# Expert weights cast once to bf16 in DRAM during attention, with bf16 loads moved from the Pool queue to the Activation queue

A Trainium2 kernel in raw Bass for eight cores, reviewed for correctness before it was run.

## The reference

~~~python
import numpy as np
import jax
import jax.numpy as jnp
def _softmax(x, axis=-1):
    return jax.nn.softmax(x, axis=axis)
def _gelu(x):
    return jax.nn.gelu(x, approximate=True)
def _silu(x):
    return jax.nn.silu(x)
def _sigmoid(x):
    return jax.nn.sigmoid(x)
def _layernorm(x, axis=-1, eps=1e-5):
    m = jnp.mean(x, axis=axis, keepdims=True)
    v = jnp.var(x, axis=axis, keepdims=True)
    return (x - m) / jnp.sqrt(v + eps)
def _scatter_add(tgt, idx, src, axis=0):
    return tgt.at[idx].add(src)
def _segment_sum(src, seg, n):
    return jax.ops.segment_sum(src, seg, n)
kernel_name = 'mk_seq_preln_d1_jaxref_1024_10f608'
def setup_inputs(seed: int = 0):
    np.random.seed(seed)
    _w = jnp.asarray
    def _L0_attn_setup():
        import jax, jax.numpy as jnp
        import numpy as np
        DIM = 1024
        HEADS = 16
        DHEAD = 64
        INNER = HEADS * DHEAD
        B, N = (1, 2048)
        ROPE_BASE = 10000.0
        LN_EPS = 1e-05
        def rope_tables(seq_len, d, dtype):
            theta = 1.0 / ROPE_BASE ** (jnp.arange(0, d, 2, dtype=dtype) / d)
            pos = jnp.arange(seq_len, dtype=dtype)
            freqs = pos[:, None] * theta[None, :]
            emb = jnp.concatenate([freqs, freqs], axis=-1)
            return (jnp.cos(emb), jnp.sin(emb))
        def apply_rotary(x, cos, sin):
            x1, x2 = (x[..., ::2], x[..., 1::2])
            x_rot = jnp.stack([-x2, x1], axis=-1).reshape(x.shape)
            return x * cos + x_rot * sin
        key = jax.random.key(seed)
        ks = jax.random.split(key, 6)
        x = jax.random.normal(ks[0], (B, N, DIM), dtype=jnp.float32)
        gamma = jnp.ones((DIM,), dtype=jnp.float32)
        Wq = jax.random.normal(ks[1], (DIM, INNER), dtype=jnp.float32) * 0.02
        Wkv = jax.random.normal(ks[2], (DIM, 2 * INNER), dtype=jnp.float32) * 0.02
        W_bilinear = jnp.eye(DHEAD, dtype=jnp.float32)[None] + jax.random.normal(ks[3], (HEADS, DHEAD, DHEAD), dtype=jnp.float32) * 0.02
        Wo = jax.random.normal(ks[4], (INNER, DIM), dtype=jnp.float32) * 0.02
        return {'x': x, 'gamma': gamma, 'Wq': Wq, 'Wkv': Wkv, 'W_bilinear': W_bilinear, 'Wo': Wo}
    _L0_attn_in = _L0_attn_setup()
    def _L0_ffn_setup():
        import jax, jax.numpy as jnp
        import numpy as np
        B, S, D, H, E, K = (4, 1024, 1024, 2048, 8, 2)
        key = jax.random.key(seed)
        ks = jax.random.split(key, 5)
        s = 0.02
        return {'x': jax.random.normal(ks[0], (B, S, D), jnp.float32), 'W1': jax.random.normal(ks[1], (E, H, D), jnp.float32) * s, 'b1': jnp.zeros((E, H), jnp.float32), 'W2': jax.random.normal(ks[2], (E, D, H), jnp.float32) * s, 'b2': jnp.zeros((E, D), jnp.float32), 'Wg': jax.random.normal(ks[3], (E, D), jnp.float32) * s, 'bg': jnp.zeros((E,), jnp.float32)}
    _L0_ffn_in = _L0_ffn_setup()
    _d = {
        "L0_attn_x": _L0_attn_in["x"],
        "L0_attn_gamma": _L0_attn_in["gamma"],
        "L0_attn_Wq": _L0_attn_in["Wq"],
        "L0_attn_Wkv": _L0_attn_in["Wkv"],
        "L0_attn_W_bilinear": _L0_attn_in["W_bilinear"],
        "L0_attn_Wo": _L0_attn_in["Wo"],
        "L0_ffn_W1": _L0_ffn_in["W1"],
        "L0_ffn_b1": _L0_ffn_in["b1"],
        "L0_ffn_W2": _L0_ffn_in["W2"],
        "L0_ffn_b2": _L0_ffn_in["b2"],
        "L0_ffn_Wg": _L0_ffn_in["Wg"],
        "L0_ffn_bg": _L0_ffn_in["bg"],
    }
    _x0 = _d["L0_attn_x"]
    _d["L0_attn_x"] = jax.random.normal(jax.random.fold_in(jax.random.key(seed), 1), (4, 4096, 1024), dtype=_x0.dtype)
    del _x0
    return _d
def reference(L0_attn_x, L0_attn_gamma, L0_attn_Wq, L0_attn_Wkv, L0_attn_W_bilinear, L0_attn_Wo, L0_ffn_W1, L0_ffn_b1, L0_ffn_W2, L0_ffn_b2, L0_ffn_Wg, L0_ffn_bg):
    def _L0_attn_ref(x, gamma, Wq, Wkv, W_bilinear, Wo):
        import jax, jax.numpy as jnp
        import numpy as np
        DIM = 1024
        HEADS = 16
        DHEAD = 64
        INNER = HEADS * DHEAD
        B, N = (1, 2048)
        ROPE_BASE = 10000.0
        LN_EPS = 1e-05
        def rope_tables(seq_len, d, dtype):
            theta = 1.0 / ROPE_BASE ** (jnp.arange(0, d, 2, dtype=dtype) / d)
            pos = jnp.arange(seq_len, dtype=dtype)
            freqs = pos[:, None] * theta[None, :]
            emb = jnp.concatenate([freqs, freqs], axis=-1)
            return (jnp.cos(emb), jnp.sin(emb))
        def apply_rotary(x, cos, sin):
            x1, x2 = (x[..., ::2], x[..., 1::2])
            x_rot = jnp.stack([-x2, x1], axis=-1).reshape(x.shape)
            return x * cos + x_rot * sin
        b, n, _ = x.shape
        mu = jnp.mean(x, axis=-1, keepdims=True)
        var = jnp.var(x, axis=-1, keepdims=True)
        xn = (x - mu) / jnp.sqrt(var + LN_EPS) * gamma
        q = xn @ Wq
        kv = xn @ Wkv
        k, v = jnp.split(kv, 2, axis=-1)
        def to_heads(t):
            return t.reshape(b, n, HEADS, DHEAD).transpose(0, 2, 1, 3)
        q, k, v = map(to_heads, (q, k, v))
        cos, sin = rope_tables(n, DHEAD, x.dtype)
        q = apply_rotary(q, cos, sin) * DHEAD ** (-0.5)
        k = apply_rotary(k, cos, sin)
        kt = jnp.einsum('bhnd,hde->bhne', k, W_bilinear)
        sim = jnp.einsum('bhid,bhjd->bhij', q, kt)
        attn = jax.nn.softmax(sim, axis=-1)
        out = jnp.einsum('bhij,bhjd->bhid', attn, v)
        out = out.transpose(0, 2, 1, 3).reshape(b, n, INNER)
        return out @ Wo
    def _L0_ffn_ref(x, W1, b1, W2, b2, Wg, bg):
        import jax, jax.numpy as jnp
        import numpy as np
        B, S, D, H, E, K = (4, 1024, 1024, 2048, 8, 2)
        b, s, d = x.shape
        xt = x.reshape(-1, d)
        gate_logits = xt @ Wg.T + bg
        w, idx = jax.lax.top_k(gate_logits, K)
        w = jax.nn.softmax(w, axis=1)
        h = jax.nn.relu(jnp.einsum('td,ehd->eth', xt, W1) + b1[:, None, :])
        y = jnp.einsum('eth,eoh->eto', h, W2) + b2[:, None, :]
        comb = (jax.nn.one_hot(idx, E, dtype=xt.dtype) * w[..., None]).sum(axis=1)
        out = jnp.einsum('eto,te->to', y, comb)
        return out.reshape(b, s, d)
    x = L0_attn_x
    x = x + _L0_attn_ref(_layernorm(x, axis=-1), L0_attn_gamma, L0_attn_Wq, L0_attn_Wkv, L0_attn_W_bilinear, L0_attn_Wo)
    x = x + _L0_ffn_ref(_layernorm(x, axis=-1), L0_ffn_W1, L0_ffn_b1, L0_ffn_W2, L0_ffn_b2, L0_ffn_Wg, L0_ffn_bg)
    return x
~~~

## The kernel before

This version passed the check below.

Parts that the change does not touch are left out, as marked.

~~~python
import itertools
import numpy as np
import ml_dtypes
from contextlib import ExitStack
import concourse.bass as bass
import concourse.mybir as mybir
from concourse.bass_utils import run_bass_kernel_spmd
F32 = mybir.dt.float32
BF16 = mybir.dt.bfloat16
U32 = mybir.dt.uint32
AF = mybir.ActivationFunctionType
ALU = mybir.AluOpType
AX = mybir.AxisListType
SEQ = 4096
OWN = 2048
D = 1024
H = 16
DH = 64
NPAIR = 8
HID = 2048
NEXP = 8
EPS = 1e-5
SHIFT = 40.0
CAP = 640
NJ = CAP // 128
HC = CAP // 2
NY = 4
XW = D + 8
NP = 7
VT = 384
NR = 6
KB = 1024
GUESS = 1593424000.0
SBUF_BYTES = 207 * 1024
class Arena:
    def __init__(self, nc, st):
        self.words = SBUF_BYTES // 4
        self.t = st.enter_context(nc.sbuf_tensor("arena", [128, self.words], F32))
        self.off = 0
        self.marks = []
    def _alloc(self, bytes_pp):
# ... lines 42 to 44 left out
        return off
    def f32(self, cols, rows=128):
        off = self._alloc(cols * 4)
        return self.t[0:rows, off // 4: off // 4 + cols]
    def bf16(self, cols, rows=128):
        off = self._alloc(cols * 2 + (cols * 2) % 4)
        nw = (cols * 2 + 3) // 4
        return self.t[0:rows, off // 4: off // 4 + nw].bitcast(BF16)[:, 0:cols]
    def u32(self, cols):
        return self.f32(cols).bitcast(U32)
    def mark(self):
        self.marks.append(self.off)
    def reset(self):
        self.off = self.marks.pop()
class Sems:
    def __init__(self, nc, st):
        self.nc, self.st, self.of = nc, st, {}
    def __getitem__(self, name):
        if name not in self.of:
            self.of[name] = self.st.enter_context(self.nc.semaphore("s_" + name))
        return self.of[name]
def build_nc():
    nc = bass.Bass("TRN2", target_bir_lowering=False)
    dt = nc.dram_tensor
    x_roll = dt("x_roll", [SEQ, D], F32, kind="ExternalInput").ap()
    gamma = dt("gamma", [128, 8], F32, kind="ExternalInput").ap()
    wq = dt("wq", [D, D], F32, kind="ExternalInput").ap()
    wkv = dt("wkv", [D, 2 * D], F32, kind="ExternalInput").ap()
    wbt2 = dt("wbt2", [128, H * DH], F32, kind="ExternalInput").ap()
    wo = dt("wo", [128, 8 * D], F32, kind="ExternalInput").ap()
    w1t = dt("w1t", [NEXP, 128, 8 * HID], F32, kind="ExternalInput").ap()
    w2t = dt("w2t", [NEXP, 128, 16 * D], F32, kind="ExternalInput").ap()
    b1c = dt("b1c", [128, NEXP * (HID // 128)], F32, kind="ExternalInput").ap()
    b2 = dt("b2", [NEXP, D], F32, kind="ExternalInput").ap()
    wgt = dt("wgt", [128, 8 * NEXP], F32, kind="ExternalInput").ap()
    bg = dt("bg", [1, NEXP], F32, kind="ExternalInput").ap()
    costab = dt("costab", [128, SEQ], BF16, kind="ExternalInput").ap()
    sintab = dt("sintab", [128, SEQ], BF16, kind="ExternalInput").ap()
    identb = dt("identb", [128, 128], BF16, kind="ExternalInput").ap()
    ones128b = dt("ones128b", [128, 128], BF16, kind="ExternalInput").ap()
    onesrow_f = dt("onesrow_f", [1, 128], F32, kind="ExternalInput").ap()
    identf = dt("identf", [128, 128], F32, kind="ExternalInput").ap()
    iotas = dt("iotas", [128, 40], F32, kind="ExternalInput").ap()
    toks = dt("toks", [128, 16], U32, kind="ExternalInput").ap()
    blank = dt("blank", [CAP, XW // 2], F32, kind="ExternalInput").ap()
    trib = dt("trib", [128, 128], BF16, kind="ExternalInput").ap()
    xbuf = dt("xbuf", [NEXP * OWN, XW // 2], F32).ap()
    aod = dt("aod", [7, 128, OWN], BF16).ap()
    out = dt("out", [OWN + CAP, D], F32, kind="ExternalOutput").ap()
    with ExitStack() as st:
        S = Sems(nc, st)
        A = Arena(nc, st)
        PB = st.enter_context(nc.psum_tensor("PB", [128, 4096], F32))
        pb = [PB[:, i * 512:(i + 1) * 512] for i in range(8)]
        pbT = PB[:, 3584:4096].bitcast(BF16)
        pbV = [PB[:, 0:512].bitcast(BF16), PB[:, 512:1024].bitcast(BF16)]
        c_ident = A.bf16(128)
        c_ones128b = A.bf16(128)
        c_onesrow = A.f32(128, rows=1)
        c_wbt = A.bf16(H * DH)
        c_b1 = A.f32(NEXP * (HID // 128))
        c_wg = A.bf16(8 * NEXP)
        c_bg = A.f32(NEXP)
        c_identf = A.f32(128)
        c_iota = A.f32(40)
        c_tok = A.u32(16)
        c_tri = A.bf16(128)
        c_gamma = A.f32(8)
        c_eps = A.f32(1)
        c_eps2 = A.f32(1)
        s_bias = A.f32(NPAIR)
        s_nm = A.f32(4)
        s_bv = A.f32(16, rows=1)
        n_st = [A.f32(12) for _ in range(4)]
        n_mv = [A.f32(4) for _ in range(4)]
# ... lines 120 to 180 left out
        A.off = base + 99 * KB
        f_w1 = [A.bf16(8 * HID), None]
        A.off = base + 49 * KB
        f_w2 = [A.bf16(16 * D), None]
        A.off = base + 135 * KB
        f_w1[1] = A.bf16(8 * HID)
        f_w2[1] = A.bf16(16 * D)
        A.off = p_off
        n_xn = [A.bf16(D) for _ in range(4)]
# ... lines 190 to 201 left out
        BEHIND, LAST = 7, 40
# ... lines 203 to 287 left out
        UNITS = len(unit_no)
# ... lines 289 to 299 left out
        FILLED = [off for off in range(6, 128) if off % 32 not in (1, 2, 3)]
        FILLED_END = [off for off in range(18, 128) if off % 32 not in (1, 2, 3)]
        COST = {"o": 1.0, "l": 1.0, "x": 0.7, "g": 0.4, "w": 1.0, "p": 2.0, "e": 0.2, "a": 0.2}
# ... lines 303 to 315 left out
        def group_of(q):
            return (q + 1) // 2
        def piece_pe(e, q, kind, i, piece, last):
            if kind in "rswea":
                return
# ... lines 321 to 369 left out
            if last:
                r.then_inc(S["fu"], 1)
        def weights_dve(e, q):
            gam = c_gamma.unsqueeze(2).broadcast_to((128, 8, 128))
# ... lines 374 to 384 left out
        def unit_dve(e, q, kind, i):
# ... lines 386 to 392 left out
            bank = pb[6 + u % 2]
            e.wait_ge(S["fu"], u + 1)
            if kind in "kq":
                n = raw_no[q, kind, i]
# ... lines 397 to 404 left out
            elif kind == "v":
                g = group_of(q)
                if g >= 2 and i in (0, 8):
                    e.wait_ge(S["av"], 128 * (2 * g - 2))
                if g == 1 and i == 0:
                    e.wait_ge(S["ap"], 32)
# ... lines 411 to 413 left out
            elif kind == "b":
# ... lines 415 to 418 left out
                if q:
                    e.wait_ge(S["fu"], unit_no[q - 1, "n", 2] + 1)
                e.tensor_tensor(out=a_sqq[i], in0=a_qT[q % 2][:, toks], in1=a_qT[q % 2][:, toks],
                                op=ALU.mult).then_inc(S["sqq"], 1)
            elif kind == "n":
                if q:
                    e.wait_ge(S["fu"], unit_no[q - 1, "t", 0] + 1)
                e.tensor_reduce(s_nm[:, i:i + 1], bank, axis=AX.X, op=ALU.max).then_inc(S["fe"], 1)
                if i == last_n[q]:
# ... lines 428 to 434 left out
        def turn_dve(e, q, kind, i, toks):
# ... lines 436 to 442 left out
            if kind == "r":
# ... lines 444 to 448 left out
                if i >= 4:
                    e.wait_ge(S["fu"], unit_no[q, "n", 0] + 1)
                elif q:
                    e.wait_ge(S["fu"], unit_no[q - 1, "n", 1] + 1)
                e.tensor_tensor(out=a_sqk[i % 4], in0=a_kT[q % 2][:, toks],
                                in1=a_kT[q % 2][:, toks], op=ALU.mult).then_inc(S["sqk"], 1)
            else:
                if 4 * q + i >= 2:
                    pq, pi = (4 * q + i - 2) // 4, (4 * q + i - 2) % 4
                    e.wait_ge(S["fu"], unit_no[pq, "b", pi] + 1)
                e.tensor_tensor(out=a_qr[i % 2], in0=a_t1[n % 3], in1=a_sw[n % 3],
                                op=ALU.add).then_inc(S["qr"], 1)
# ... lines 461 to 537 left out
        def end_unit_dve(e, kind, i):
# ... lines 539 to 550 left out
            if kind == "o":
                m, oh = i // 2, i % 2
                half = r_x[m % NR][:, oh * 512:(oh + 1) * 512]
                if oh == 0:
                    e.wait_ge(S[f"rx{m % NR}"], 16 * (m // NR + 1))
                e.wait_ge(S["fu"], u + 1)
                e.tensor_tensor(out=half, in0=half, in1=bank, op=ALU.add).then_inc(S["fe"], 1)
            elif kind == "l":
                m, oh = i // 2, i % 2
                half = r_x[m % NR][:, oh * 512:(oh + 1) * 512]
                emptied(e, 8, "o", i)
                e.wait_ge(S["fu"], u + 1)
                e.tensor_tensor(out=half, in0=half, in1=bank, op=ALU.add).then_inc(S["fe"], 1)
                emptied(e, 8, "l", i)
# ... lines 565 to 573 left out
            elif kind == "g":
                sl = slice(i * 8, (i + 1) * 8)
                e.wait_ge(S["fu"], u + 1)
                e.tensor_tensor(out=f_lg[:, sl], in0=bank[:, 0:8], in1=c_bg,
                                op=ALU.add).then_inc(S["fe"], 1)
# ... lines 579 to 584 left out
            else:
                if i == 3:
                    weigh_dve(e, i)
                e.wait_ge(S["fu"], u + 1)
                if i == 3:
                    e.tensor_reduce(f_cnt[:, 0:1], bank[:, 32:40], axis=AX.X,
# ... lines 591 to 680 left out
        def turned_act(e, m):
            u = unit_no[8, "x", m]
            e.wait_ge(S["fu"], u + 1)
            if m >= 2:
                e.wait_ge(S["fu"], unit_no[8, "g", m - 2] + 1)
            e.activation(out=f_tT[m % 2], in_=pb[6 + u % 2].bitcast(BF16),
                         func=AF.Copy).then_inc(S["fx"], 1)
# ... lines 688 to 718 left out
        NX = 9
# ... lines 720 to 839 left out
                e.dma_start(out=n_x[t % NX], in_=x_roll[t * 128:(t + 1) * 128, :]).then_inc(
                    S[f"x{t % NX}"], 16)
        def begin_pool(e):
            for t in range(LAST):
                for kind, i in units_with(t):
                    if kind in "kq":
                        swap_dma(e, 0, kind, i)
        def const_act(e):
            e.dma_start(out=c_ident, in_=identb[:]).then_inc(S["c_ident"], 16)
            e.dma_start(out=c_gamma, in_=gamma[:]).then_inc(S["cs"], 16)
            e.dma_start(out=c_ones128b, in_=ones128b[:]).then_inc(S["cs"], 16)
            e.dma_start(out=c_onesrow, in_=onesrow_f[:]).then_inc(S["cs"], 16)
            e.dma_start(out=c_identf, in_=identf[:]).then_inc(S["cs"], 16)
            e.dma_start(out=c_bg, in_=bg[:].broadcast_to((128, NEXP))).then_inc(S["cs"], 16)
            e.dma_start(out=c_b1, in_=b1c[:]).then_inc(S["cs"], 16)
            e.dma_start(out=c_iota, in_=iotas[:]).then_inc(S["cs"], 16)
            e.dma_start(out=c_tok, in_=toks[:]).then_inc(S["cs"], 16)
            e.dma_start(out=c_tri, in_=trib[:]).then_inc(S["cs"], 16)
            e.dma_start(out=a_cos, in_=costab[:]).then_inc(S["tcos"], 16)
            e.dma_start(out=a_sin, in_=sintab[:]).then_inc(S["tsin"], 16)
        NCS = 9
        def weights_pool(e, q):
            if q:
                e.wait_ge(S["fu"], unit_no[q - 1, "q", 3] + 1)
            e.dma_start(out=a_wq.rearrange("p (d f) -> p d f", d=8),
                        in_=wq[:, q * 128:(q + 1) * 128].rearrange(
                            "(d p) f -> p d f", p=128)).then_inc(S["wq"], 16)
            if q:
                e.wait_ge(S["fu"], unit_no[q - 1, "k", 7] + 1)
            e.dma_start(out=a_wk.rearrange("p (d f) -> p d f", d=8),
                        in_=wkv[:, q * 128:(q + 1) * 128].rearrange(
                            "(d p) f -> p d f", p=128)).then_inc(S["wk"], 16)
            g = group_of(q)
            if q % 2 and q < 7 or q == 0:
                if g >= 2:
                    e.wait_ge(S["fu"], unit_no[2 * g - 2, "v", 15] + 1)
                elif g == 1:
                    e.wait_ge(S["v0"], 16)
                e.dma_start(out=a_wv.rearrange("p (d f) -> p d f", d=8),
                            in_=wkv[:, D + g * 256:D + (g + 1) * 256].rearrange(
                                "(d p) f -> p d f", p=128)).then_inc(S["wv"], 16)
        def late(j):
            return 5 + j * 28 // 31
        def scores_pe(e, n):
            p, qc, js = n // 128, n // 32 % 4, n % 32
            if n >= 2:
                e.wait_ge(S["exp"], n - 1)
            if n % 128 == 0:
                e.wait_ge(S["fe"], unit_no[p, "b", 3] + 1)
                e.wait_ge(S["kt"], 8 * p + 8)
# ... lines 890 to 895 left out
        def values_pe(e, n):
# ... lines 897 to 902 left out
            for hp in range(2):
# ... lines 904 to 906 left out
                r = e.matmul(pb[4 + hp], a_v[p // 2 % 2][:, v0:v0 + 128],
                             a_p[n % NP][:, hp * 512:(hp + 1) * 512],
                             start=(js == 0), stop=(js == 31))
            r.then_inc(S["av"], 1)
        def values_at(s):
            for c in (s // 32 - 1, s // 32):
# ... lines 913 to 946 left out
        def after_step(steps):
            todo = [[] for _ in range(128 + 10)]
            for off in range(128):
                for kind, i, piece, last in steps[off]:
                    if last and kind == "x":
                        todo[off + 1].append(("x", i))
                    if last and kind == "g" and i % 4 == 3:
                        todo[off + 9].append(("p", i // 4))
            return todo[:128], [a for later in todo[128:] for a in later]
        def attn_act(e):
# ... lines 957 to 959 left out
            for n in range(1024):
                p = n // 128
                if n % 128 == 0:
                    e.wait_ge(S["fe"], unit_no[p, "z", 0] + 1)
                e.wait_ge(S["sim"], n + 1)
                if n >= NP:
                    e.wait_ge(S["av"], n - NP + 1)
                e.activation(out=a_p[n % NP], in_=PB[:, (n % 2) * 1024:(n % 2 + 1) * 1024],
                             func=AF.Exp, bias=s_bias[:, p:p + 1]).then_inc(S["exp"], 1)
                if p == 7:
                    for kind, i in after[n % 128]:
                        (turned_act if kind == "x" else weight_act)(e, i)
            for kind, i in late_ones:
                (turned_act if kind == "x" else weight_act)(e, i)
            e.wait_ge(S["av"], 1024)
            e.wait_ge(S["quo"], 31)
            e.activation(out=a_rec[64:128, :], in_=pb[5][0:64, :], func=AF.Copy).then_inc(
                S["aex"], 1)
            e.activation(out=a_av[0:64, :], in_=pb[4][0:64, :], func=AF.Copy).then_inc(
                S["aex"], 1)
            e.activation(out=a_av[64:128, :], in_=pb[5][64:128, :], func=AF.Copy).then_inc(
                S["aex"], 1)
            for kind, i, piece, last in left:
                if last and kind == "x":
                    turned_act(e, i)
                if last and kind == "g" and i % 4 == 3:
                    weight_act(e, i // 4)
        def divide_at(c):
            return (1, 7, 12, 17, 22) if c < 28 else (1, 3, 4, 5, 6)
        def divide_dve(e, c, k):
            p, qc = c // 4, c % 4
            if k == 0:
                e.wait_ge(S["av"], 32 * (c + 1))
                if c:
                    e.wait_ge(S["quo"], c)
                if c == 31:
                    e.tensor_copy(a_rec[0:64, :], pb[4][64:128, :]).then_inc(S["aev"], 2)
                    return
                e.tensor_copy(a_rec[0:64, :], pb[4][64:128, :])
                e.tensor_copy(a_av[0:64, :], pb[4][0:64, :]).then_inc(S["aev"], 1)
                e.tensor_copy(a_rec[64:128, :], pb[5][0:64, :])
                e.tensor_copy(a_av[64:128, :], pb[5][64:128, :]).then_inc(S["aev"], 1)
                return
            part = slice((k - 1) * 128, k * 128)
            e.wait_ge(S["aev"], 2 * c + 2)
            if c == 31:
                e.wait_ge(S["aex"], 3 if k == 4 else 1)
            e.reciprocal(a_rec[:, part], a_rec[:, part]).then_inc(S["rec"], 1)
            if k < 4:
                return
            if c >= 27:
                dst = a_aoT[:, p * OWN + qc * 512:p * OWN + (qc + 1) * 512]
                if c == 27:
                    e.wait_ge(S["fu"], unit_no[7, "z", 0] + 1)
            else:
                dst = a_ao[c % 2]
                if c >= 2:
                    e.wait_ge(S[f"ao{c % 2}"], 16 * (c // 2))
            e.wait_ge(S["rec"], 4 * c + 4)
            e.tensor_tensor(out=dst, in0=a_av, in1=a_rec, op=ALU.mult).then_inc(S["quo"], 1)
        def attn_dve(e):
            for p in range(NPAIR):
                if p < 7:
                    weights_dve(e, p + 1)
                else:
                    e.wait_ge(S["fu"], unit_no[7, "z", 0] + 1)
                    e.tensor_copy(f_tail[:, :, 0].bitcast(U32), c_tok).then_inc(S["gtok"], 1)
                steps, left = filling(p)
                for off in range(128):
                    n = p * 128 + off
                    c = n // 32 - 1
                    if c >= 0 and n % 32 in divide_at(c):
                        divide_dve(e, c, divide_at(c).index(n % 32))
                    for kind, i, piece, last in steps[off]:
                        if last and p < 7:
                            unit_dve(e, p + 1, kind, i)
                        elif last:
                            end_unit_dve(e, kind, i)
            rest = [(kind, i) for kind, i, piece, last in left if last]
            early = [k for k, (kind, i) in enumerate(rest) if kind == "l" and i >= 24][0]
            for kind, i in rest[:early]:
# ... lines 1041 to 1045 left out
        def attn_sp(e):
            for p in range(7):
                steps, left = filling(p)
                for off in range(128):
                    n = p * 128 + off
                    if n >= 32 and n % 32 == 25:
                        c = n // 32 - 1
                        e.wait_ge(S["quo"], c + 1)
                        e.dma_start(out=aod[c // 4][:, c % 4 * 512:(c % 4 + 1) * 512],
                                    in_=a_ao[c % 2]).then_inc(S[f"ao{c % 2}"], 16)
                    for kind, i, piece, last in steps[off]:
                        if last and kind in "kq":
                            swap_dma(e, p + 1, kind, i)
                        if last and p == 6 and kind == "k" and i == 7:
                            e.wait_ge(S["ao0"], 16 * 12)
                            e.wait_ge(S["ao1"], 16 * 12)
# ... lines 1062 to 1066 left out
            e.dma_start(out=a_aoT[:, 6 * OWN:6 * OWN + 3 * 512],
                        in_=aod[6][:, 0:3 * 512]).then_inc(S["aol"], 16)
            e.wait_ge(S["fu"], unit_no[7, "z", 0] + 1)
            for m in range(NR):
                e.dma_start(out=r_x[m], in_=x_roll[m * 128:(m + 1) * 128, :]).then_inc(
                    S[f"rx{m}"], 16)
            for m in range(16):
                emptied(e, 8, "l", 2 * m + 1)
                e.dma_start(out=out[m * 128:(m + 1) * 128, :], in_=r_x[m % NR]).then_inc(
                    S[f"ow{m % NR}"], 16)
                if m + NR < 16:
                    e.wait_ge(S["lap"], m + 1)
                    e.wait_ge(S[f"ow{m % NR}"], 16 * (m // NR + 1))
                    e.dma_start(out=r_x[m % NR], in_=x_roll[(m + NR) * 128:(m + NR + 1) * 128, :]
                                ).then_inc(S[f"rx{m % NR}"], 16)
        def stored(e):
            for b in range(NR):
                e.wait_ge(S[f"ow{b}"], 16 * ((16 + NR - 1 - b) // NR))
        def end_pool(e):
            e.wait_ge(S["fu"], unit_no[7, "n", 1] + 1)
            e.dma_start(out=r_wo, in_=wo[:]).then_inc(S["wo"], 16)
            e.wait_ge(S["av"], 7 * 128)
            e.wait_ge(S["aol"], 16 * 7)
            e.wait_ge(S["rx5"], 16)
            e.dma_start(out=f_w1[0], in_=w1t[0]).then_inc(S["wa1"], 16)
            e.wait_ge(S["fill"], 16 * NEXP)
            e.wait_ge(S["gtok"], 1)
            for g in range(4):
                if g == 2:
                    e.wait_ge(S["av"], 1024)
                    e.dma_start(out=f_w2[0], in_=w2t[0]).then_inc(S["wa2"], 16)
                e.wait_ge(S["lap"], 4 * (g + 1))
                e.wait_ge(S["gw"], 4 * (g + 1))
                e.wait_ge(S["gdu"], 2 * (g + 1))
                for m in range(4 * g, 4 * g + 4):
                    for k in range(2):
                        e.indirect_dma_start(
                            out=xbuf[:], out_offset=bass.IndirectOffsetOnAxis(
                                ap=f_du[k][:, m:m + 1], axis=0),
                            in_=xr_w[:, m * XW // 2:(m + 1) * XW // 2],
                            in_offset=None).then_inc(S["sc"], 16)
        with nc.Block("attn") as blk:
            def sp(e):
                begin_sp(e)
                attn_sp(e)
            def pool(e):
                e.dma_start(out=c_wbt, in_=wbt2[:]).then_inc(S["wbt"], 16)
                weights_pool(e, 0)
                e.dma_start(out=c_wg, in_=wgt[:]).then_inc(S["cwg"], 16)
                begin_pool(e)
                for q in range(1, NPAIR):
                    weights_pool(e, q)
                    e.wait_ge(S["fu"], unit_no[q - 1, "n", 1] + 1)
                    for ex in ((q,) if q < 7 else (7, 0)):
                        e.dma_start(out=xbuf[ex * OWN:ex * OWN + CAP, :],
                                    in_=blank[:]).then_inc(S["fill"], 16)
                end_pool(e)
            def act(e):
                begin_act(e)
                attn_act(e)
            def pe(e):
                begin_pe(e)
                attn_pe(e)
            def dve(e):
                begin_dve(e)
                attn_dve(e)
            blk.sync(sp)
            blk.gpsimd(pool)
            blk.scalar(act)
            blk.tensor(pe)
            blk.vector(dve)
        A.off = base
        f_xT = A.bf16(8 * CAP)
        f_hT = A.bf16(16 * CAP)
        f_y = [A.f32(D) for _ in range(NY)]
        f_b2 = [[None, None], [None, A.f32(512)]]
        assert A.off <= base + 49 * KB
        A.off = base + 81 * KB
        f_rows = A.f32(NJ * XW // 2)
        f_rowb = f_rows.bitcast(BF16).rearrange("p (j f) -> p j f", f=XW)
        f_rowt = f_rows.rearrange("p (j f) -> p j f", f=XW // 2)[:, :, D // 2:D // 2 + 4]
        f_b2[0] = [A.f32(512) for _ in range(2)]
        f_b2[1][0] = A.f32(512)
        f_tok = [A.u32(NJ) for _ in range(2)]
        f_wsel = [A.f32(NJ) for _ in range(2)]
        f_wtmp = A.f32(NJ)
        assert A.off <= base + 99 * KB
        A.off = base
# ... lines 1155 to 1162 left out
        g_b2 = [A.f32(D) for _ in range(2)]
        g_t = A.f32(D)
        assert A.off <= SBUF_BYTES, A.off
        def slots_sp(e):
            e.wait_ge(S["sc"], 16 * 32)
            for ex in range(NEXP):
                if ex:
                    e.wait_ge(S["xtr"], NJ * ex)
                    e.wait_ge(S["wsel"], ex)
                e.dma_start(out=f_rows.rearrange("p (j f) -> p j f", f=XW // 2),
                            in_=xbuf[ex * OWN:ex * OWN + CAP, :].rearrange(
                                "(j p) f -> p j f", p=128)).then_inc(S["rows"], 16)
                if ex >= 2:
                    e.wait_ge(S["ya"], 2 * NJ * (ex - 1))
                for oh in range(2):
                    e.dma_start(out=f_b2[ex % 2][oh],
                                in_=b2[ex:ex + 1, oh * 512:(oh + 1) * 512].broadcast_to(
                                    (128, 512))).then_inc(S[f"b2{ex % 2}"], 16)
        def uses(b, n):
            return (n + NY - 1 - b) // NY
        def slots_pool(e):
            e.wait_ge(S["fu"], UNITS)
            e.wait_ge(S["sc"], 16 * 32)
            e.wait_ge(S["rows"], 32)
            e.dma_start(out=f_w1[1], in_=w1t[1]).then_inc(S["wb1"], 16)
            e.dma_start(out=f_w2[1], in_=w2t[1]).then_inc(S["wb2"], 16)
            for ex in range(NEXP):
                if ex + 2 < NEXP:
                    e.wait_ge(S["hmm"], 32 * (ex + 1))
                    e.dma_start(out=f_w1[ex % 2], in_=w1t[ex + 2]).then_inc(
                        S["wa1" if ex % 2 == 0 else "wb1"], 16)
                for j in range(NJ):
                    k = ex * NJ + j
                    e.wait_ge(S["yb"], k + 1)
                    if j == 0:
                        for b in range(NY):
                            e.wait_ge(S[f"ysc{b}"], 16 * uses(b, k))
                        if ex == 0:
                            stored(e)
                    e.indirect_dma_start(
                        out=out[:], out_offset=bass.IndirectOffsetOnAxis(
                            ap=f_tok[ex % 2][:, j:j + 1], axis=0),
                        in_=f_y[k % NY], in_offset=None,
                        compute_op=ALU.add).then_inc(S[f"ysc{k % NY}"], 16)
                if ex + 2 < NEXP:
                    e.wait_ge(S["ymm"], 2 * NJ * (ex + 1))
                    e.dma_start(out=f_w2[ex % 2], in_=w2t[ex + 2]).then_inc(
                        S["wa2" if ex % 2 == 0 else "wb2"], 16)
            for b in range(NY):
                e.wait_ge(S[f"ysc{b}"], 16 * uses(b, NEXP * NJ))
        def turn_slots_pe(e, ex, j):
            k = ex * NJ + j
            if j == 0:
                e.wait_ge(S["rows"], 16 * (ex + 1))
            if k >= 2:
                e.wait_ge(S["xev"], k - 1)
            for d in range(8):
                r = e.transpose(pbV[k % 2][:, d * 128:(d + 1) * 128],
                                f_rowb[:, j, d * 128:(d + 1) * 128], c_ident)
            r.then_inc(S["xtr"], 1)
        def turn_slots_act(e, ex, j):
            k = ex * NJ + j
            e.wait_ge(S["xtr"], k + 1)
            if j == 0 and ex:
                e.wait_ge(S["hmm"], 32 * ex)
            e.activation(out=f_xT.rearrange("p (d c) -> p d c", d=8)[
                :, :, j * 128:(j + 1) * 128],
                in_=pbV[k % 2].rearrange("p (d c) -> p d c", d=8),
                func=AF.Copy).then_inc(S["xev"], 1)
        def slots_act(e):
            stored(e)
            for j in range(NJ):
                turn_slots_act(e, 0, j)
            for ex in range(NEXP):
                for g in range(2):
                    for hf in range(16):
                        n = (ex * 2 + g) * 16 + hf
                        e.wait_ge(S["hmm"], n + 1)
                        if hf == 0 and ex:
                            e.wait_ge(S["ymm"], 2 * NJ * ex)
                        e.activation(out=f_hT[:, hf * CAP + g * HC:hf * CAP + (g + 1) * HC],
                                     in_=pb[n % 4][:, 0:HC], func=AF.Relu,
                                     bias=c_b1[:, ex * 16 + hf:ex * 16 + hf + 1]).then_inc(
                                         S["h"], 1)
                for j in range(NJ if ex + 1 < NEXP else 0):
                    turn_slots_act(e, ex + 1, j)
        def slots_pe(e):
            emptied(e, 8, "p", 3)
            for j in range(NJ):
                turn_slots_pe(e, 0, j)
            for ex in range(NEXP):
                wsem = "wb" if ex % 2 else "wa"
                e.wait_ge(S[wsem + "1"], 16 * (ex // 2 + 1))
                e.wait_ge(S["xev"], NJ * (ex + 1))
                for g in range(2):
                    for hf in range(16):
                        n = (ex * 2 + g) * 16 + hf
                        if n >= 4:
                            e.wait_ge(S["h"], n - 3)
                        for d in range(8):
                            r = e.matmul(
                                pb[n % 4][:, 0:HC],
                                f_w1[ex % 2][:, d * HID + hf * 128:d * HID + (hf + 1) * 128],
                                f_xT[:, d * CAP + g * HC:d * CAP + (g + 1) * HC],
                                start=(d == 0), stop=(d == 7))
                        r.then_inc(S["hmm"], 1)
                e.wait_ge(S[wsem + "2"], 16 * (ex // 2 + 1))
                for j in range(NJ):
                    e.wait_ge(S["h"], ex * 32 + (16 if (j + 1) * 128 <= HC else 32))
                    for oh in range(2):
                        k = (ex * NJ + j) * 2 + oh
                        if k >= 4:
                            e.wait_ge(S["ya"], k - 3)
                        for hf in range(16):
                            r = e.matmul(
                                pb[4 + k % 4],
                                f_hT[:, hf * CAP + j * 128:hf * CAP + (j + 1) * 128],
                                f_w2[ex % 2][:, hf * D + oh * 512:hf * D + (oh + 1) * 512],
                                start=(hf == 0), stop=(hf == 15))
                        r.then_inc(S["ymm"], 1)
                    if ex + 1 < NEXP:
                        if j == 1:
# ... lines 1285 to 1289 left out
        def slots_dve(e):
            stored(e)
            for ex in range(NEXP):
                e.wait_ge(S["rows"], 16 * (ex + 1))
                if ex >= 2:
                    for b in range(NY):
                        e.wait_ge(S[f"ysc{b}"], 16 * uses(b, NJ * (ex - 1)))
                e.tensor_copy(f_tok[ex % 2], f_rowt[:, :, 0].bitcast(U32)).then_inc(S["tok"], 1)
                e.scalar_tensor_tensor(out=f_wtmp, in0=f_rowt[:, :, 1], scalar=float(ex),
# ... lines 1299 to 1303 left out
                e.wait_ge(S[f"b2{ex % 2}"], 32 * (ex // 2 + 1))
                for j in range(NJ):
                    t = ex * NJ + j
                    if t >= NY:
                        e.wait_ge(S[f"ysc{t % NY}"], 16 * (t // NY))
                    for oh in range(2):
                        k = t * 2 + oh
                        e.wait_ge(S["ymm"], k + 1)
                        e.tensor_tensor(out=f_y[t % NY][:, oh * 512:(oh + 1) * 512],
                                        in0=f_b2[ex % 2][oh],
# ... lines 1314 to 1319 left out
        def dense_sp(e):
            stored(e)
            e.wait_ge(S["fu"], UNITS)
            for m in range(16):
                e.dma_start(out=g_res[m], in_=out[m * 128:(m + 1) * 128, :]).then_inc(
# ... lines 1325 to 1337 left out
        def dense_pool(e):
            e.wait_ge(S["sc"], 16 * 32)
            for ex in range(1, NEXP):
                e.wait_ge(S["dh"], ex * 64)
                e.dma_start(out=f_w1[0], in_=w1t[ex]).then_inc(S["dw1"], 16)
                e.wait_ge(S["dyev"], ex * 32)
                e.dma_start(out=f_w2[0], in_=w2t[ex]).then_inc(S["dw2"], 16)
        def dense_act(e):
            for ex in range(NEXP):
                for tc in range(4):
                    for hf in range(16):
                        n = (ex * 4 + tc) * 16 + hf
                        e.wait_ge(S["dhmm"], n + 1)
                        if hf == 0 and n:
                            e.wait_ge(S["dymm"], (ex * 4 + tc) * 8)
                        e.activation(out=g_hT[:, hf * 512:(hf + 1) * 512], in_=pb[hf % 4],
                                     func=AF.Relu,
                                     bias=c_b1[:, ex * 16 + hf:ex * 16 + hf + 1]).then_inc(
                                         S["dh"], 1)
        def dense_pe(e):
            emptied(e, 8, "p", 3)
            e.wait_ge(S["sc"], 16 * 32)
            for m in range(16):
                if m:
# ... lines 1362 to 1366 left out
            for ex in range(NEXP):
                if ex:
                    e.wait_ge(S["dw1"], 16 * ex)
                else:
                    e.wait_ge(S["wa1"], 16)
                for tc in range(4):
                    for hf in range(16):
# ... lines 1374 to 1388 left out
                    elif tc == 0:
                        e.wait_ge(S["wa2"], 16)
                    for m4 in range(4):
                        m = tc * 4 + m4
# ... lines 1393 to 1481 left out
def _host_constants():
# ... lines 1483 to 1491 left out
    return dict(costab=bf(cosfm), sintab=bf(sinfm), identb=bf(identb),
# ... lines 1493 to 1495 left out
                iotas=np.tile(np.concatenate([np.arange(8), np.tile(np.arange(8) * OWN, 4)])[
# ... lines 1497 to 1506 left out
def make_in_maps(L0_attn_x, L0_attn_gamma, L0_attn_Wq, L0_attn_Wkv, L0_attn_W_bilinear,
                 L0_attn_Wo, L0_ffn_W1, L0_ffn_b1, L0_ffn_W2, L0_ffn_b2, L0_ffn_Wg,
                 L0_ffn_bg):
    C = np.ascontiguousarray
    x = np.asarray(L0_attn_x, dtype=np.float32)
    consts = _host_constants()
    A = np.asarray(L0_attn_W_bilinear, np.float32).transpose(0, 2, 1)
# ... lines 1514 to 1551 left out
_NC_CACHE = {}
# ... lines 1553 to 1564 left out
~~~

## The change

The expert weights `w1t` and `w2t` are converted from float32 to bf16 copies, `w1h` and `w2h`, in DRAM. The conversion is 128 Pool-queue DMAs, one every seven attention steps, threaded between the Pool queue's weight loads and blank fills. The slot path then reads half the bytes per expert and issues those loads from the Activation queue, except the first `f_w1[0]` load, which stays on the Pool queue. In the slot path the Pool queue is left with the indirect accumulates.

~~~diff
--- before.py
+++ after.py
@@ -89,8 +89,10 @@
     blank = dt("blank", [CAP, XW // 2], F32, kind="ExternalInput").ap()
     trib = dt("trib", [128, 128], BF16, kind="ExternalInput").ap()
     xbuf = dt("xbuf", [NEXP * OWN, XW // 2], F32).ap()
     aod = dt("aod", [7, 128, OWN], BF16).ap()
+    w1h = dt("w1h", [NEXP, 128, 8 * HID], BF16).ap()
+    w2h = dt("w2h", [NEXP, 128, 16 * D], BF16).ap()
     out = dt("out", [OWN + CAP, D], F32, kind="ExternalOutput").ap()
     with ExitStack() as st:
         S = Sems(nc, st)
         A = Arena(nc, st)
@@ -857,15 +859,26 @@
             e.dma_start(out=c_tri, in_=trib[:]).then_inc(S["cs"], 16)
             e.dma_start(out=a_cos, in_=costab[:]).then_inc(S["tcos"], 16)
             e.dma_start(out=a_sin, in_=sintab[:]).then_inc(S["tsin"], 16)
         NCS = 9
+        def cast_pool(e, p, first, last):
+            for k in range(16 * NEXP):
+                s = 7 * k + 3
+                if p * 128 + first <= s < p * 128 + last:
+                    ex, src, dst = (k // 16, w1t, w1h) if k % 16 < 8 else (k // 16, w2t, w2h)
+                    cols = slice(k % 8 * 2048, (k % 8 + 1) * 2048)
+                    e.wait_ge(S["av"], s)
+                    e.dma_start(out=dst[ex][:, cols], in_=src[ex][:, cols]).then_inc(
+                        S["cast"], 16)
         def weights_pool(e, q):
             if q:
+                cast_pool(e, q - 1, 0, 28)
                 e.wait_ge(S["fu"], unit_no[q - 1, "q", 3] + 1)
             e.dma_start(out=a_wq.rearrange("p (d f) -> p d f", d=8),
                         in_=wq[:, q * 128:(q + 1) * 128].rearrange(
                             "(d p) f -> p d f", p=128)).then_inc(S["wq"], 16)
             if q:
+                cast_pool(e, q - 1, 28, 108)
                 e.wait_ge(S["fu"], unit_no[q - 1, "k", 7] + 1)
             e.dma_start(out=a_wk.rearrange("p (d f) -> p d f", d=8),
                         in_=wkv[:, q * 128:(q + 1) * 128].rearrange(
                             "(d p) f -> p d f", p=128)).then_inc(S["wk"], 16)
@@ -978,8 +991,10 @@
             e.activation(out=a_av[0:64, :], in_=pb[4][0:64, :], func=AF.Copy).then_inc(
                 S["aex"], 1)
             e.activation(out=a_av[64:128, :], in_=pb[5][64:128, :], func=AF.Copy).then_inc(
                 S["aex"], 1)
+            e.wait_ge(S["cast"], 16 * 16 * NEXP)
+            e.dma_start(out=f_w2[0], in_=w2h[0]).then_inc(S["wa2"], 16)
             for kind, i, piece, last in left:
                 if last and kind == "x":
                     turned_act(e, i)
                 if last and kind == "g" and i % 4 == 3:
@@ -1087,15 +1102,13 @@
             e.dma_start(out=r_wo, in_=wo[:]).then_inc(S["wo"], 16)
             e.wait_ge(S["av"], 7 * 128)
             e.wait_ge(S["aol"], 16 * 7)
             e.wait_ge(S["rx5"], 16)
-            e.dma_start(out=f_w1[0], in_=w1t[0]).then_inc(S["wa1"], 16)
+            e.wait_ge(S["cast"], 16 * 16 * NEXP)
+            e.dma_start(out=f_w1[0], in_=w1h[0]).then_inc(S["wa1"], 16)
             e.wait_ge(S["fill"], 16 * NEXP)
             e.wait_ge(S["gtok"], 1)
             for g in range(4):
-                if g == 2:
-                    e.wait_ge(S["av"], 1024)
-                    e.dma_start(out=f_w2[0], in_=w2t[0]).then_inc(S["wa2"], 16)
                 e.wait_ge(S["lap"], 4 * (g + 1))
                 e.wait_ge(S["gw"], 4 * (g + 1))
                 e.wait_ge(S["gdu"], 2 * (g + 1))
                 for m in range(4 * g, 4 * g + 4):
@@ -1119,8 +1132,9 @@
                     e.wait_ge(S["fu"], unit_no[q - 1, "n", 1] + 1)
                     for ex in ((q,) if q < 7 else (7, 0)):
                         e.dma_start(out=xbuf[ex * OWN:ex * OWN + CAP, :],
                                     in_=blank[:]).then_inc(S["fill"], 16)
+                    cast_pool(e, q - 1, 108, 128)
                 end_pool(e)
             def act(e):
                 begin_act(e)
                 attn_act(e)
@@ -1180,18 +1194,9 @@
                                     (128, 512))).then_inc(S[f"b2{ex % 2}"], 16)
         def uses(b, n):
             return (n + NY - 1 - b) // NY
         def slots_pool(e):
-            e.wait_ge(S["fu"], UNITS)
-            e.wait_ge(S["sc"], 16 * 32)
-            e.wait_ge(S["rows"], 32)
-            e.dma_start(out=f_w1[1], in_=w1t[1]).then_inc(S["wb1"], 16)
-            e.dma_start(out=f_w2[1], in_=w2t[1]).then_inc(S["wb2"], 16)
             for ex in range(NEXP):
-                if ex + 2 < NEXP:
-                    e.wait_ge(S["hmm"], 32 * (ex + 1))
-                    e.dma_start(out=f_w1[ex % 2], in_=w1t[ex + 2]).then_inc(
-                        S["wa1" if ex % 2 == 0 else "wb1"], 16)
                 for j in range(NJ):
                     k = ex * NJ + j
                     e.wait_ge(S["yb"], k + 1)
                     if j == 0:
@@ -1203,12 +1208,8 @@
                         out=out[:], out_offset=bass.IndirectOffsetOnAxis(
                             ap=f_tok[ex % 2][:, j:j + 1], axis=0),
                         in_=f_y[k % NY], in_offset=None,
                         compute_op=ALU.add).then_inc(S[f"ysc{k % NY}"], 16)
-                if ex + 2 < NEXP:
-                    e.wait_ge(S["ymm"], 2 * NJ * (ex + 1))
-                    e.dma_start(out=f_w2[ex % 2], in_=w2t[ex + 2]).then_inc(
-                        S["wa2" if ex % 2 == 0 else "wb2"], 16)
             for b in range(NY):
                 e.wait_ge(S[f"ysc{b}"], 16 * uses(b, NEXP * NJ))
         def turn_slots_pe(e, ex, j):
             k = ex * NJ + j
@@ -1232,19 +1233,29 @@
         def slots_act(e):
             stored(e)
             for j in range(NJ):
                 turn_slots_act(e, 0, j)
+            e.wait_ge(S["fu"], UNITS)
+            e.wait_ge(S["sc"], 16 * 32)
+            e.dma_start(out=f_w1[1], in_=w1h[1]).then_inc(S["wb1"], 16)
+            e.dma_start(out=f_w2[1], in_=w2h[1]).then_inc(S["wb2"], 16)
             for ex in range(NEXP):
                 for g in range(2):
                     for hf in range(16):
                         n = (ex * 2 + g) * 16 + hf
                         e.wait_ge(S["hmm"], n + 1)
-                        if hf == 0 and ex:
+                        if g == 0 and hf == 0 and ex:
                             e.wait_ge(S["ymm"], 2 * NJ * ex)
+                            if ex + 1 < NEXP:
+                                e.dma_start(out=f_w2[(ex + 1) % 2], in_=w2h[ex + 1]).then_inc(
+                                    S["wb2" if ex % 2 == 0 else "wa2"], 16)
                         e.activation(out=f_hT[:, hf * CAP + g * HC:hf * CAP + (g + 1) * HC],
                                      in_=pb[n % 4][:, 0:HC], func=AF.Relu,
                                      bias=c_b1[:, ex * 16 + hf:ex * 16 + hf + 1]).then_inc(
                                          S["h"], 1)
+                if ex + 2 < NEXP:
+                    e.dma_start(out=f_w1[ex % 2], in_=w1h[ex + 2]).then_inc(
+                        S["wa1" if ex % 2 == 0 else "wb1"], 16)
                 for j in range(NJ if ex + 1 < NEXP else 0):
                     turn_slots_act(e, ex + 1, j)
         def slots_pe(e):
             emptied(e, 8, "p", 3)
~~~

## The check

The check is the build for the chip, then a run in the instruction-level simulator with its race detector on. The run must end, and the outputs must be finite and agree with the reference within bounds. The ways it can end:

A. it passes
B. a data race: two accesses to the same memory (SBUF, PSUM or DRAM) that nothing orders, a PSUM bank conflict among them
C. a semaphore race: a wait that different increments can meet, or an increment or clear that is not ordered with a wait and can change what the wait sees
D. deadlock or hang: instructions wait on each other for ever, whether the build finds the cycle, the simulator stops, or the run times out
E. NaN or inf turns up in an output or on the way
F. wrong values: finite, but they differ from the reference by more than the check allows
G. a read of memory that was never written or still holds another tile's data, or an access out of bounds
H. the build refuses the kernel: no space, an operand or instruction that the hardware rules do not allow, or a check of the builder such as low-precision accumulation
I. the chip stops the program with an error

## The review, before the run

**Cast counts.** `s = 7 * k + 3` for k = 0..127 runs from 3 to 892, all inside pairs 0 to 6. The calls with `q - 1` for q = 1..7 and ranges 0–28, 28–108 and 108–128 cover each `s` once. That is 128 DMAs and 2048 increments, equal to `16 * 16 * NEXP`. Both readers wait for the full total, so no partial count can be mistaken. Each DMA writes its own columns. A casting DMA must come from GpSimd (the Trainium skill, "DMA: Bandwidth & Descriptors"), and these do. The new bf16 loads need no cast, so the Activation queue may issue them.

**Slot-path weights.** `f_w1[ex % 2]` is reloaded after `hmm` reaches 32·(ex+1), when PE has finished that expert's first layer. `f_w2[(ex + 1) % 2]` is reloaded after `ymm` reaches 2·NJ·ex, when the previous expert's second layer is done. Each of `wa1`, `wb1`, `wa2` and `wb2` gets four loads, matching `16 * (ex // 2 + 1)`. Dropping the `ymm` wait for g = 1 removes only a repeat of the same value.

**Buffer reuse.** The first load into `f_w1[1]` and `f_w2[1]` loses its `rows >= 32` wait. `slots_act` begins with `stored(e)`, then waits for `xtr`, `fu >= UNITS` and `sc >= 512`, which covers the `r_x` stores, the PE units and the scatters. `f_w2[0]` now follows `av >= 1024` and `quo >= 31`, without the old `lap`, `gw` and `gdu` waits. The hidden arena layout leaves a small doubt there. The dense path still uses `w1t`/`w2t` and the same first loads.

**Pool order against attention: least trust.** Units of pair q are filled during attention pair q−1. `attn_dve` calls `unit_dve(e, p + 1, kind, i)`, and at the start of pair p it calls `weights_dve(e, p + 1)`. `attn_act` waits for `unit_no[p, "z", 0]` before step 128p. The weights of pair q are therefore needed from the start of attention pair q−1.

The old `weights_pool(e, q)` waited only for units of pair q−1, and for q = 1 also for `v0`, all of which finish before attention pair q−1 starts. The new code first runs `cast_pool(e, q - 1, 0, 28)`, whose `e.wait_ge(S["av"], s)` counts steps of attention pair q−1 itself.

With q = 1:
- Pool waits for `av` at 3, 10, 17 and 24 before issuing the `a_wq` load for pair 1.
- It then waits at 31, 38, …, 101 before issuing the `a_wk` load, and the `a_wv` load follows that.
- By `late(j)`, value 24 is placed at step 25 and value 101 at about step 104.
- `FILLED` starts at offset 6, so PE meets pair-1 projection pieces long before step 104. Those pieces need the pair-1 weights.
- DVE enters `weights_dve(e, 1)` before any step of pair 0. Its body is hidden, but it applies gamma to these weights and so must wait for their arrival.
- Chunk 1's values restart `pb[4]` and `pb[5]` with `start=(js == 0)`, so they need chunk 0 copied out by `divide_dve`. In DVE's in-order stream that copy lies behind `weights_dve(e, 1)`.

The cycle is: Pool waits for `av`, PE waits for scaled weights and for DVE's evacuation, DVE waits for `wq`/`wk`, and those loads sit behind Pool's wait. `av` should stop early in pair 0. Nothing else issues these loads. To fit the unit waits, the interleaved casts would have to name pair q−2, with pair 6's casts placed elsewhere.

**Numerics.** The weights were already rounded to bf16 by the load, so the values are unchanged.

Chances: A 6%, B 3%, C 1%, D 86%, E 0.5%, F 1%, G 1%, H 1%, I 0.5%.

Forecast: D

## The result

The version deadlocked.

~~~text
DeadlockException: Deadlock detected!
simulate(): machine quiescent with 5 timeline(s) still parked — deadlock:
  core 0 I-100: parked on SemWait { wait: SyncWait { sync_type: semaphore, id: 110, ant_name: Some("s_fe"), wait_mode: sem_ge_imm, wait_value: Some(22), wait_reg: None }, receive_overhead_ns: 0 }
  core 0 I-1277: parked on SemWait { wait: SyncWait { sync_type: semaphore, id: 170, ant_name: Some("s_sim"), wait_mode: sem_ge_imm, wait_value: Some(8), wait_reg: None }, receive_overhead_ns: 4 }
  core 0 I-14530: parked on SemWait { wait: SyncWait { sync_type: semaphore, id: 138, ant_name: Some("s_wq"), wait_mode: sem_ge_imm, wait_value: Some(32), wait_reg: None }, receive_overhead_ns: 11 }
  core 0 I-5216: parked on SemWait { wait: SyncWait { sync_type: semaphore, id: 177, ant_name: Some("s_wsc"), wait_mode: sem_ge_imm, wait_value: Some(4), wait_reg: None }, receive_overhead_ns: 12 }
  core 0 I-624: parked on SemWait { wait: SyncWait { sync_type: semaphore, id: 148, ant_name: Some("s_av"), wait_mode: sem_ge_imm, wait_value: Some(10), wait_reg: None }, receive_overhead_ns: 8 }
  Core 0: PE waits for DVE, DVE waits for PL, PL waits for PE.
  The program has branches, so an instruction said to be still to come may never run.
  Core 0: PE is stuck at I-5216 (EventSemaphore, just before kernel.py:336): s_wsc (Sem177) is 2 and must be >= 4. DVE I-14531 (TensorTensor, kernel.py:379) would add 1, but comes 1 instruction after I-14530, where DVE is stuck; 13 more instructions would add to it.
  Core 0: DVE is stuck at I-14530 (EventSemaphore, just before kernel.py:379): s_wq (Sem138) is 16 and must be >= 32. PL I-631 (DMACopy, kernel.py:876) would add 16, but comes 7 instructions after I-624, where PL is stuck; 6 more instructions would add to it.
  Core 0: PL is stuck at I-624 (EventSemaphore, just before kernel.py:870): s_av (Sem148) is 3 and must be >= 10. PE I-5223 (Matmult, kernel.py:920) would add 1, but comes 7 instructions after I-5216, where PE is stuck; 1020 more instructions would add to it.
  Core 0: ACT is stuck at I-1277 (EventSemaphore, just before kernel.py:980): s_sim (Sem170) is 7 and must be >= 8. PE I-5220 (Matmult, kernel.py:904) would add 1, but comes 4 instructions after I-5216, where PE is stuck; 1016 more instructions would add to it.
  Core 0: SP is stuck at I-100 (EventSemaphore, just before kernel.py:473): s_fe (Sem110) is 21 and must be >= 22. DVE I-14539 (TensorCopy, kernel.py:401) would add 1, but comes 9 instructions after I-14530, where DVE is stuck; 278 more instructions would add to it.
~~~

## The repair

A later version passed the same check. Against the failing version:

~~~diff
--- before.py
+++ after.py
@@ -864,26 +864,28 @@
             for k in range(16 * NEXP):
                 s = 7 * k + 3
                 if p * 128 + first <= s < p * 128 + last:
                     ex, src, dst = (k // 16, w1t, w1h) if k % 16 < 8 else (k // 16, w2t, w2h)
                     cols = slice(k % 8 * 2048, (k % 8 + 1) * 2048)
                     e.wait_ge(S["av"], s)
                     e.dma_start(out=dst[ex][:, cols], in_=src[ex][:, cols]).then_inc(
                         S["cast"], 16)
         def weights_pool(e, q):
+            if q >= 2:
+                cast_pool(e, q - 2, 0, 28)
             if q:
-                cast_pool(e, q - 1, 0, 28)
                 e.wait_ge(S["fu"], unit_no[q - 1, "q", 3] + 1)
             e.dma_start(out=a_wq.rearrange("p (d f) -> p d f", d=8),
                         in_=wq[:, q * 128:(q + 1) * 128].rearrange(
                             "(d p) f -> p d f", p=128)).then_inc(S["wq"], 16)
+            if q >= 2:
+                cast_pool(e, q - 2, 28, 108)
             if q:
-                cast_pool(e, q - 1, 28, 108)
                 e.wait_ge(S["fu"], unit_no[q - 1, "k", 7] + 1)
             e.dma_start(out=a_wk.rearrange("p (d f) -> p d f", d=8),
                         in_=wkv[:, q * 128:(q + 1) * 128].rearrange(
                             "(d p) f -> p d f", p=128)).then_inc(S["wk"], 16)
             g = group_of(q)
             if q % 2 and q < 7 or q == 0:
                 if g >= 2:
                     e.wait_ge(S["fu"], unit_no[2 * g - 2, "v", 15] + 1)
                 elif g == 1:
@@ -1079,38 +1081,38 @@
                                             in_=aod[k]).then_inc(S["aol"], 16)
             e.wait_ge(S["ao0"], 16 * 14)
             e.wait_ge(S["ao1"], 16 * 13)
             e.dma_start(out=a_aoT[:, 6 * OWN:6 * OWN + 3 * 512],
                         in_=aod[6][:, 0:3 * 512]).then_inc(S["aol"], 16)
             e.wait_ge(S["fu"], unit_no[7, "z", 0] + 1)
             for m in range(NR):
                 e.dma_start(out=r_x[m], in_=x_roll[m * 128:(m + 1) * 128, :]).then_inc(
                     S[f"rx{m}"], 16)
+            e.wait_ge(S["av"], 7 * 128)
+            e.wait_ge(S["aol"], 16 * 7)
+            e.wait_ge(S["rx5"], 16)
+            e.wait_ge(S["cast"], 16 * 16 * NEXP)
+            e.dma_start(out=f_w1[0], in_=w1h[0]).then_inc(S["wa1"], 16)
             for m in range(16):
                 emptied(e, 8, "l", 2 * m + 1)
                 e.dma_start(out=out[m * 128:(m + 1) * 128, :], in_=r_x[m % NR]).then_inc(
                     S[f"ow{m % NR}"], 16)
                 if m + NR < 16:
                     e.wait_ge(S["lap"], m + 1)
                     e.wait_ge(S[f"ow{m % NR}"], 16 * (m // NR + 1))
                     e.dma_start(out=r_x[m % NR], in_=x_roll[(m + NR) * 128:(m + NR + 1) * 128, :]
                                 ).then_inc(S[f"rx{m % NR}"], 16)
         def stored(e):
             for b in range(NR):
                 e.wait_ge(S[f"ow{b}"], 16 * ((16 + NR - 1 - b) // NR))
         def end_pool(e):
             e.wait_ge(S["fu"], unit_no[7, "n", 1] + 1)
             e.dma_start(out=r_wo, in_=wo[:]).then_inc(S["wo"], 16)
-            e.wait_ge(S["av"], 7 * 128)
-            e.wait_ge(S["aol"], 16 * 7)
-            e.wait_ge(S["rx5"], 16)
-            e.wait_ge(S["cast"], 16 * 16 * NEXP)
-            e.dma_start(out=f_w1[0], in_=w1h[0]).then_inc(S["wa1"], 16)
             e.wait_ge(S["fill"], 16 * NEXP)
             e.wait_ge(S["gtok"], 1)
             for g in range(4):
                 e.wait_ge(S["lap"], 4 * (g + 1))
                 e.wait_ge(S["gw"], 4 * (g + 1))
                 e.wait_ge(S["gdu"], 2 * (g + 1))
                 for m in range(4 * g, 4 * g + 4):
                     for k in range(2):
                         e.indirect_dma_start(
@@ -1127,19 +1129,21 @@
                 weights_pool(e, 0)
                 e.dma_start(out=c_wg, in_=wgt[:]).then_inc(S["cwg"], 16)
                 begin_pool(e)
                 for q in range(1, NPAIR):
                     weights_pool(e, q)
                     e.wait_ge(S["fu"], unit_no[q - 1, "n", 1] + 1)
                     for ex in ((q,) if q < 7 else (7, 0)):
                         e.dma_start(out=xbuf[ex * OWN:ex * OWN + CAP, :],
                                     in_=blank[:]).then_inc(S["fill"], 16)
-                    cast_pool(e, q - 1, 108, 128)
+                    if q >= 2:
+                        cast_pool(e, q - 2, 108, 128)
+                cast_pool(e, 6, 0, 128)
                 end_pool(e)
             def act(e):
                 begin_act(e)
                 attn_act(e)
             def pe(e):
                 begin_pe(e)
                 attn_pe(e)
             def dve(e):
                 begin_dve(e)
~~~

## Which parts matter

Each of these was run through the same check:

- the repair without its part at lines 1103 to 1107 (from `e.wait_ge(S["av"], 7 * 128)`) of the failing version: failed with a data race ("RaceCondition: Single-core race (core 0) / WRITE(arena) without proper synchronization with prior op WRITE(arena) that updates s_wa1 to 16, but this WRITE only waited on s_wa1 >= 0. Both are SDMA packets (numbered per (queue, engine) ring, over the whole run, in the order their producers registered them): prior is packets on HWDGE queue of SP (qSPDynamicHW) engines 0,1,2,3,4,5,6,7,8,9,10,11,12,13,14,15 (#240 on engine 0); current is packets on SWDGE queue 0 (qPoolDynamic) engines 0,1,2,3,4,5,6,7,8,9,10,11,12,13,14,15 (#183 on engine 0): different DMA que")
- only the part of the repair at lines 873 to 874 (from `if q:`) of the failing version: deadlocked, as before
- only the part of the repair at lines 879 to 880 (from `if q:`) of the failing version: deadlocked, as before
- only the part of the repair at lines 1088 to 1088 (from `for m in range(16):`) of the failing version: deadlocked, as before
- only the part of the repair at lines 1103 to 1107 (from `e.wait_ge(S["av"], 7 * 128)`) of the failing version: deadlocked, as before
- only the part of the repair at lines 1136 to 1136 (from `cast_pool(e, q - 1, 108, 128)`) of the failing version: deadlocked, as before

## Why

**The fault.** The failing version runs `cast_pool(e, q - 1, 0, 28)` and `cast_pool(e, q - 1, 28, 108)` inside `weights_pool(e, q)`, ahead of the `a_wq` and `a_wk` loads. Each cast first does `e.wait_ge(S["av"], s)`, which counts steps of attention pair q−1. Projections of pair q fill that same pair, so pair q's weights must arrive near its start. The casts make them arrive only after it has progressed.

**Code order, q = 1.**
- Pool: `s = 7 * k + 3` gives waits at 3, 10, 17 and 24, then the `fu` wait, then the `a_wq` load. From the wait for 10 (I-624), the instructions are DMA, wait 17, DMA, wait 24, DMA, `fu` wait, load. That puts the load at I-631, the instruction the tool names.
- DVE: `weights_dve(e, p + 1)` comes before all steps of pair 0, and its wait for `wq` comes before its first increment of `wsc`.
- PE: `FILLED` starts at offset 6. `late(j)` places values 0 and 1 at step 5, value 2 at step 6 and value 9 at step 13. So the first filler piece stands before the tenth `av` increment; `attn_pe` is not printed, and the tool's count of 3 puts the piece after the third.

**Who waits for whom.** PE stops with `av` at 3 and `sim` at 7, which fits step 6, waiting for `wsc` >= 4. DVE holds the two missing increments behind `wq` >= 32. Pool holds the `wq` load behind `av` >= 10, which only PE can supply. ACT, parked at `sim` >= 8, and SP, parked at `fe` >= 22, wait downstream and are not in the cycle.

**The repair.** The interleaved casts now name pair `q - 2` and run only for `q >= 2`. Their waits then concern an attention pair whose filler weight loads stand earlier in Pool's queue. The `fu` wait that follows also depends on that pair. This removes the cycle; it does not merely hide the report.
- Changing 873–874 alone leaves the `a_wk` load behind `av` waits of 31 to 101, and it deadlocked.
- Changing 879–880 alone leaves the `av` >= 10 wait ahead of `a_wq`, and it deadlocked.
- The change at 1136 keeps the count complete. Calls with `q - 2` reach pairs 0 to 5, so `cast_pool(e, 6, 0, 128)` supplies pair 6 and the total remains 128 casts. Alone it deadlocked, because the `av` >= 10 wait ahead of `a_wq` is untouched.

**Unrelated lines.** Moving the `f_w1[0]` load from `end_pool` to SP does not touch the cycle. Either half alone (1088 or 1103–1107) deadlocked as before. With the rest of the repair but the Pool load kept, the run failed with a race: SP and Pool both wrote that buffer under `s_wa1`. That race comes from issuing the load twice. The report sets Pool's `wa1` write against an earlier SP one, so that run had got past the wait that stopped pair 0.

**Not settled.** The three cast parts without the load move are not run together, so whether they pass alone is unknown. By the code they remove the cycle. The bodies at kernel.py:336 and 379 are not printed; the tool text shows what they wait for.

## On a chip

Yes, by the code this would hang on a chip too: the three waits form a closed cycle that no timing can open. The Trainium skill's "Debugging Trainium Hangs" lists an unsatisfiable set of semaphore waits among the usual causes of a hang; no chip run is shown.

## The review in hindsight

The review was right. The deciding step was to ask in which attention pair Pool's wait could be met: "counts steps of attention pair q−1 itself", set against `attn_dve` calling `weights_dve(e, p + 1)` at the start of pair p. It then wrote out 3, 10, 17 and 24 for q = 1, and Pool was found stuck at 10. It also foresaw the shape of the repair, casts naming pair q−2 with pair 6 placed elsewhere.

The review inferred from a hidden body that `weights_dve` waits for the loads, and said so. The tool confirmed it with `s_wq` at 16 of 32.

One point was surplus. The review added to the cycle that chunk 1's values need DVE's evacuation of `pb[4]` and `pb[5]`. PE stopped in chunk 0, at the first filler piece, so that dependency was never reached. `FILLED` starting at 6 and `late(j)` would have put the stopping point at two or three `av` increments, depending on the order within step 6, which is not printed.

## What to carry to other kernels

When background work is threaded into an in-order queue and paced by a progress semaphore, list what later in that queue the progress itself needs. In a software pipeline, check which stage consumes each load: here pair q's weights are used during attention pair q−1, so a wait ahead of the load for a step of pair q−1 that comes after the first use of those weights closes a cycle. Write out the first trip's wait values and compare them with the highest value the counter can reach before the held load is needed. When shifting such work by a stage, recount the total so that the last stage's share is still issued.
